# A change to a kernel

A Trainium2 kernel in Tile. Each change is traced through the code before it is run; then its result is given, and at the end why.

## The inputs

From the reference program:

~~~python
kernel_name = 'mk_gnn_preln_d1_gnn_r8_98e71b'
_drawn_inputs = setup_inputs
def setup_inputs(seed: int=0):
    np.random.seed(seed)
    _w = jnp.asarray
    def _rec_inputs():
        import jax
        import jax.numpy as jnp
        _gk = jax.random.key(seed)
        x = -0.0005121 + 1.001 * jax.random.normal(jax.random.fold_in(_gk, 1), (12500, 64), jnp.float32)
        _s = jax.random.randint(jax.random.fold_in(_gk, 2), (100000,), 0, 12500, jnp.int32)
        _d = jax.random.randint(jax.random.fold_in(_gk, 3), (100000,), 0, 12500, jnp.int32)
        _loop = jnp.arange(12500, dtype=jnp.int32)
        src = jnp.concatenate([_s, _d, _loop])
        dst = jnp.concatenate([_d, _s, _loop])
        _o = jnp.argsort(dst, stable=True)
        src = src[_o]
        dst = dst[_o]
        edge_weight1 = jax.random.uniform(jax.random.fold_in(_gk, 12), (212500, 1), jnp.float32, 0.0, 0.999999)
        return (x, src, dst, edge_weight1)
    x, src, dst, edge_weight1 = _rec_inputs()
    def _L0_gnn_setup():
        import jax, jax.numpy as jnp
        import numpy as np
        N_NODES = 6250
        N_EDGES = 100000
        NODE_NF = 64
        HIDDEN_NF = 128
        def _linear_params(key, fan_in, fan_out):
            kw, kb = jax.random.split(key)
            bound = 1.0 / np.sqrt(fan_in)
            W = jax.random.uniform(kw, (fan_in, fan_out), minval=-bound, maxval=bound, dtype=jnp.float32)
            b = jax.random.uniform(kb, (fan_out,), minval=-bound, maxval=bound, dtype=jnp.float32)
            return (W, b)
        key = jax.random.key(seed)
        ks = jax.random.split(key, 8)
        h = jax.random.normal(ks[0], (N_NODES, NODE_NF), dtype=jnp.float32)
        row = jax.random.randint(ks[1], (N_EDGES,), 0, N_NODES)
        col = jax.random.randint(ks[2], (N_EDGES,), 0, N_NODES)
        dist = jax.random.uniform(ks[3], (N_EDGES, 1), dtype=jnp.float32)
        eW1, eb1 = _linear_params(ks[4], 2 * NODE_NF + 1, HIDDEN_NF)
        eW2, eb2 = _linear_params(ks[5], HIDDEN_NF, HIDDEN_NF)
        nW1, nb1 = _linear_params(ks[6], HIDDEN_NF + NODE_NF, HIDDEN_NF)
        nW2, nb2 = _linear_params(ks[7], HIDDEN_NF, NODE_NF)
        return {'h': h, 'row': row, 'col': col, 'dist': dist, 'eW1': eW1, 'eb1': eb1, 'eW2': eW2, 'eb2': eb2, 'nW1': nW1, 'nb1': nb1, 'nW2': nW2, 'nb2': nb2}
    _L0_gnn_all = _L0_gnn_setup()
    _L0_gnn_in = {k: v for k, v in _L0_gnn_all.items() if k in ('eW1', 'eb1', 'eW2', 'eb2', 'nW1', 'nb1', 'nW2', 'nb2')}
    del _L0_gnn_all
    return {'x': x, 'src': src, 'dst': dst, 'edge_weight1': edge_weight1, 'L0_gnn_eW1': _L0_gnn_in['eW1'], 'L0_gnn_eb1': _L0_gnn_in['eb1'], 'L0_gnn_eW2': _L0_gnn_in['eW2'], 'L0_gnn_eb2': _L0_gnn_in['eb2'], 'L0_gnn_nW1': _L0_gnn_in['nW1'], 'L0_gnn_nb1': _L0_gnn_in['nb1'], 'L0_gnn_nW2': _L0_gnn_in['nW2'], 'L0_gnn_nb2': _L0_gnn_in['nb2']}
def setup_inputs(seed=0):
    import zlib
    import numpy as np
    out = dict(_drawn_inputs(seed))
    spreads = {}
    factors = {'edge_weight1': 43.543, 'L0_gnn_eb1': 2.706, 'L0_gnn_nb1': 4.602}
    for name, (base, spread) in spreads.items():
        noise = np.random.default_rng([zlib.crc32(name.encode()), seed]).standard_normal(out[name].shape)
        drawn = base * np.exp(spread * noise) if base else spread * noise
        out[name] = jnp.asarray(drawn.astype(out[name].dtype))
    for name, factor in factors.items():
        out[name] = (out[name] * factor).astype(out[name].dtype)
    return out
~~~

## The kernel

This version passes the check below. Parts that the changes do not touch are left out, as marked.

~~~python
import itertools
from contextlib import ExitStack
import concourse.bass as bass
import concourse.tile as tile
from concourse import mybir
from concourse._compat import with_exitstack
from concourse.masks import make_identity
F32 = mybir.dt.float32
F32R = mybir.dt.float32r
F16 = mybir.dt.float16
BF16 = mybir.dt.bfloat16
I32 = mybir.dt.int32
AF = mybir.ActivationFunctionType
OP = mybir.AluOpType
AX = mybir.AxisListType
PSUM = bass.MemoryType.PSUM
DRAM = bass.MemoryType.DRAM
P = 128
L = 125
# ... lines 20 to 26 left out
TB = BLK // P
PAIR = 2 * BLK
G = 4
W = 144
EPS = 1e-5
LEVELS = [(1, 18, 0), (1, 32, 0), (2, 57, 32), (2, 79, 96), (2, 100, 96), (2, 121, 128), (1, 133, 64), (1, 144, 64)]
LEVELS += [(1, 158, 32), (1, 168, 64), (1, 178, 96), (1, 188, 96), (1, 199, 64), (1, 208, 96)]
ENDS = [P * sum(n for n, _, _ in LEVELS[: w + 1]) for w in range(len(LEVELS))]
SURE = [end - spare for end, (_, _, spare) in zip(ENDS, LEVELS)]
# ... lines 36 to 48 left out
def tile_gnn(ctx: ExitStack, tc: tile.TileContext, x, src, dst, ew, eW1, eb1, eW2, eb2, nW1, nb1, nW2, nb2, out):
    nc = tc.nc
    N, D = x.shape
    H = eW2.shape[0]
    E = src.shape[0]
    assert D == 64 and H == P and N % L == 0
    NB = N // L
# ... lines 56 to 59 left out
    assert LEVELS[-1][1] == -(-E // BLK) and PAD < BLK and PAD % FEW == 0 and (-PAD) % HALF >= FEW
    const = ctx.enter_context(tc.tile_pool(name="const", bufs=1))
    dram = ctx.enter_context(tc.tile_pool(name="dram", bufs=1, space=DRAM))
    q = dram.tile([(NB * CAP + 1) * P, W], F32, name="q")
    zeros = const.tile([ZP, P * G * W // ZP], F32, name="zeros")
    nc.gpsimd.memset(zeros, 0.0)
    quads = q[: NB * ROWS, :].rearrange("(b s) w -> b (s w)", s=G * ROWS)
    fills = [
        (w, B, r)
        for w, (_, _, spare) in enumerate(LEVELS)
        for r in range(SURE[w], ENDS[w], P)
        for B in range(0, NB // G, ZB)
    ]
    ready_at = {w: FILL0 + FILL_EACH * i + FILL_LATE for i, (w, _, _) in enumerate(fills)}
    filled = {w: [] for w in ready_at}
    def fill(w, B, r):
        part = quads[B : B + ZB, r * G * W : min(r + P, ENDS[w]) * G * W].rearrange("b (r n) -> r b n", r=ZP)
        i = nc.scalar.dma_start(part, zeros[:, None, : part.shape[-1]].to_broadcast(list(part.shape))).ins
        for group in ("rows", "loads"):
            tc.declare_no_dep(i, group=group, reason="rows of ranks that lie before the empty slots")
        tc.add_to_no_dep_group(f"fills{w}", i)
        filled[w].append(i.name)
    def rows16(dma, to, of):
        for part in (slice(0, 112), slice(112, L)):
# ... lines 84 to 88 left out
    fp = feeding.enter_context(tc.tile_pool(name="fp", bufs=3, side="right"))
    fp1 = feeding.enter_context(tc.tile_pool(name="fp1", bufs=1, side="right"))
    lp = listing.enter_context(tc.tile_pool(name="lists", bufs=1, side="right"))
    xss = [fp1.tile([P, CH, D], F32, name=f"xs{i}") for i in range(3)]
    x0 = lp.tile([P, NE, D], F32, name="x0")
    srcR = lp.tile([NP, PAIR], I32, name="srcR")
    NT = -(-NP // HB)
    dstR = lp.tile([P, NT, 2, HALF], I32, name="dstR")
    firstR = lp.tile([P, NT], I32, name="firstR")
# ... lines 98 to 106 left out
    ones = const.tile([1, P], F32, name="ones")
    nc.vector.memset(ones, 1.0)
    warm = const.tile([1, 1], F32, name="warm")
# ... lines 110 to 115 left out
    nc.scalar.dma_start(three[0:2, :], rows_of(eW1[2 * D : 2 * D + 1, :], 2))
# ... lines 117 to 132 left out
    at = HB + NP - 1 - (NT - 1) * HB
# ... lines 134 to 137 left out
    ident = const.tile([P, P], F32, name="ident")
    make_identity(nc, ident)
    identb = const.tile([P, P], BF16, name="identb")
    nc.vector.tensor_copy(identb, ident)
    part_i = const.tile([P, 1], I32, name="part_i")
    nc.gpsimd.iota(part_i, pattern=[[0, 1]], base=0, channel_multiplier=1)
    part = const.tile([P, 1], F32, name="part")
    nc.vector.tensor_copy(part, part_i)
    part1 = const.tile([P, 1], F32, name="part1")
    nc.vector.tensor_scalar(part1, part, 1.0, None, op0=OP.add)
    nodes_i = const.tile([P, L], I32, name="nodes_i")
    nc.gpsimd.iota(nodes_i, pattern=[[1, L]], base=1, channel_multiplier=0)
    nodes1 = const.tile([P, L], F32, name="nodes1")
    nc.vector.tensor_copy(nodes1, nodes_i)
    diff = const.tile([P, P], I32, name="diff")
    nc.gpsimd.iota(diff, pattern=[[1, P]], base=0, channel_multiplier=-1)
    w1 = const.tile([P, 2, H], F32, name="w1")
    w1n = const.tile([P, H], F32, name="w1n")
# ... lines 156 to 161 stand in the diff
    nc.vector.scalar_tensor_tensor(same, plus, -float(HB), part, op0=OP.mult, op1=OP.add)
    row = const.tile([P, 2], F32, name="row")
    nc.vector.tensor_copy(row[:, 0:1], same)
    nc.vector.tensor_scalar(row[:, 1:2], plus, float(STEP), None, op0=OP.mult)
    nc.vector.tensor_scalar(plus, same, float(WL + 2), None, op0=OP.is_equal)
    nc.vector.scalar_tensor_tensor(same, plus, -1e6, same, op0=OP.mult, op1=OP.add)
    extras = [const.tile([P, 2, HALF], F32, name=f"extra{i}") for i in range(2)]
    for extra in extras:
        nc.vector.tensor_copy(extra, plus[:, :, None].to_broadcast([P, 2, HALF]))
    before = const.tile([P, P], BF16, name="before")
    nc.vector.tensor_scalar(before, diff, 0.5, float(G), op0=OP.is_gt, op1=OP.mult)
    since = const.tile([P, P], BF16, name="since")
    nc.vector.tensor_scalar(since, diff, 0.5, float(G), op0=OP.is_lt, op1=OP.mult)
    earlier = const.tile([P, TB, TB], BF16, name="earlier")
# ... lines 176 to 178 left out
    none = const.tile([P, NB], BF16, name="none")
    nc.vector.memset(none, 0.0)
    bad = const.tile([P, 2], F32, name="bad")
    nc.vector.memset(bad, 0.0)
    ta = dram.tile([P * NB, 2 * H], F32, name="ta")
    tb = dram.tile([P * NB, 2 * H], F32, name="tb")
    ews = dram.tile([2, NP, 2, 2, HALF], F32, name="ews")
    rowsD = const.tile([P, NT, 2, HALF], BF16, name="rowsD")
    tb0 = dram.tile([P * NE, 2 * H], F32, name="tb0")
    tb00 = dram.tile([P * G, 2 * H], F32, name="tb00")
    ta_buckets, tb_buckets = (t.rearrange("(l b) f -> l b f", b=NB) for t in (ta, tb))
    def product(s, hr, ps, tag, to):
        abs_ = []
        for a in range(2):
            half = slice(a * D, (a + 1) * D)
            ab = ps.tile([P, G // 2, H], F32, name="ab", tag=tag)
            for i in range(G // 2):
                nc.tensor.matmul(ab[:, i], hr[half, i, :], w1[half, s, :], start=True, stop=True)
            abs_.append(ab)
        to = to.rearrange("l (i a) k h -> l a k i h", a=2)
        for a in range(2):
            nc.scalar.copy(halves(to[:, a, 0]), abs_[a])
# ... lines 201 to 207 stand in the diff
    NW = 3
    wins = [const.tile([P, 2, 2, 2, H], F32, name=f"win{i}") for i in range(NW)]
    sels = [const.tile([P, P], BF16, name=f"sel{i}") for i in range(NW)]
    for win in wins:
        nc.vector.memset(win, 0.0)
    def last_rows_of(win):
        for a in range(2):
            at = a * HB + WL
            for g in range(2):
                nc.gpsimd.dma_start(win[at : at + 3, g, a], three2)
    for xs in xss:
        nc.gpsimd.memset(xs, 0.0)
    w2 = const.tile([P, H], F32, name="w2")
    w1g = const.tile([P, H], F32, name="w1g")
    w2n = const.tile([P, D], F32, name="w2n")
    nb1c = const.tile([P, 1], F32, name="nb1c")
    nb2b = const.tile([P, D], F32, name="nb2b")
    b2f = const.tile([P, G, H], F32, name="b2f")
    eb2r = b2f[0:1, 0, :]
    def later_weights():
        nc.gpsimd.dma_start(b2f[0:1], bass.AP(tensor=eb2.tensor, offset=eb2.offset, ap=[[0, 1], [0, G], [1, H]]))
        nc.gpsimd.dma_start(w2, eW2)
        nc.gpsimd.dma_start(w1g, nW1[D:, :])
        nc.gpsimd.dma_start(w2n, nW2)
        nc.gpsimd.dma_start(nb1c, bass.AP(tensor=nb1.tensor, offset=nb1.offset, ap=[[1, P], [1, 1]]))
        nc.gpsimd.dma_start(nb2b, rows_of(nb2, P))
        for a in range(2):
            nc.gpsimd.dma_start(w1n[a * D : (a + 1) * D, :], nW1[:D, :])
    out_rows = out.rearrange("(l b) d -> l b d", b=NB)
    def nodes_in(B, sb):
        b = B * G
# ... lines 239 to 265 stand in the diff
    ld = ctx.enter_context(tc.tile_pool(name="ld", bufs=3))
    wk = ctx.enter_context(tc.tile_pool(name="wk", bufs=2))
    cnt = ctx.enter_context(tc.tile_pool(name="cnt", bufs=1))
    qsp = ctx.enter_context(tc.tile_pool(name="qs", bufs=8))
    top = ctx.enter_context(tc.tile_pool(name="to", bufs=6))
    with ExitStack() as work:
        mm = work.enter_context(tc.tile_pool(name="mm", bufs=4, space=PSUM))
        p2p = work.enter_context(tc.tile_pool(name="p2", bufs=2, space=PSUM))
        sgp = work.enter_context(tc.tile_pool(name="sg", bufs=1, space=PSUM))
        work.enter_context(
            tc.manual_schedule(
# ... lines 277 to 285 stand in the diff
        nc.vector.tensor_scalar(zone, nodes1[:, :NB], -(0.5 + G / 2), 1.0 / G, op0=OP.add, op1=OP.mult)
        nc.vector.tensor_scalar(zone, zone, float(3 * 2**22), None, op0=OP.add)
        nc.vector.tensor_scalar(zone, zone, -float(3 * 2**22), None, op0=OP.add)
        nc.vector.scalar_tensor_tensor(zone, zone, float(ROWS * G - G), numbers, op0=OP.mult, op1=OP.add)
        nc.vector.tensor_copy(upto, zone)
        blk, lists, ranked, summed = {}, {}, {}, {}
        nblocks = -(-E // BLK)
        needed = [min(w for w, (_, end, _) in enumerate(LEVELS) if s < end) for s in range(nblocks)]
        def load_rows(s):
            if s < nblocks:
                p, g = s // 2, s % 2
                if s == 0:
# ... lines 298 to 306 left out
        def spread(s):
            if s < nblocks:
                p, g = s // 2, s % 2
                bc = mm.tile([P, HALF], F32, name="bc", tag="mm")
                nc.tensor.matmul(bc, sels[p % NW], rowsD[:, p // HB, g], start=True, stop=True)
                lists[s] = bc
        def load(s):
            if s < nblocks:
# ... lines 315 to 320 left out
                if g == 0:
                    of = identb[:, p % HB :: HB][:, :, None].to_broadcast([P, 2, HB])
                    nc.scalar.copy(sels[p % NW].rearrange("p (a m) -> p a m", a=2), of)
# ... lines 324 to 331 left out
        def count(s):
            if s >= nblocks:
                return
            for _ in before_count.pop(s, ()):
# ... lines 336 to 338 left out
            def picked():
                bc = lists.pop(s)
                nc.vector.scalar_tensor_tensor(halves(pick), bc, same, extras[p % 2][:, g], op0=OP.is_equal, op1=OP.add)
# ... lines 342 to 345 left out
            if n < BLK:
                nc.vector.memset(oh, 0.0)
                shape.append([n % P, 1, n // P])
            for k, m, at in shape:
                if k * m:
                    nc.vector.tensor_tensor(
                        oh[:k, at : at + m],
                        numbers[:k, None, :].to_broadcast([k, m, NB]),
                        mine[:k, at : at + m, None].to_broadcast([k, m, NB]),
                        op=OP.is_equal,
                    )
            each = wk.tile([P, NB], BF16, name="each")
            with nc.allow_low_precision("whole numbers up to eight"):
                nc.vector.tensor_reduce(each, oh.rearrange("p t b -> p b t"), AX.X, OP.add)
            spread(s)
            yield
            if s:
                counted(s - 1)
            nc.tensor.matmul(upto, before, each, start=False, stop=True, skip_group_check=True)
# ... lines 365 to 369 left out
            wide = [P, TB, TB]
            nc.vector.tensor_tensor(
                alike, mine[:, :, None].to_broadcast(wide), mine[:, None, :].to_broadcast(wide), op=OP.is_equal
            )
            nc.vector.tensor_tensor(terms[:, :, NB:], alike, earlier, op=OP.mult)
            yield
            nc.vector.tensor_tensor(terms[:, :, :NB], oh, upto[:, None, :].to_broadcast([P, TB, NB]), op=OP.mult)
            rank = wk.tile([P, TB], F32, name="rank")
            nc.vector.tensor_reduce(rank, terms, AX.X, OP.add)
            to = top.tile([P, TB], I32, name="to")
# ... lines 380 to 383 left out
            yield
        def counted(s):
            nc.tensor.matmul(upto, since, summed.pop(s), start=False, stop=True, skip_group_check=True)
            limits = [(SURE[w] + 0.1, OP.is_gt) for w in ready_at if s + 1 == ready_at[w]]
            closed = s + 1 == nblocks or needed[s + 1] != needed[s]
            if closed:
                limits.append((SURE[needed[s]] - 0.1, OP.is_lt))
            if s + 1 == nblocks:
                limits.append((ROWS + 0.1, OP.is_gt))
            for limit, op in limits:
                u = wk.tile([1, NB + 1], F32, name="u")
                nc.vector.tensor_tensor(u[:, :NB], upto[:1], zone[:1], op=OP.subtract)
                nc.vector.tensor_scalar(u[:, :NB], u[:, :NB], float(G * limit), None, op0=op)
                nc.vector.tensor_reduce(u[:, NB:], u[:, :NB], AX.X, OP.max)
# ... lines 398 to 403 stand in the diff
            n = min(BLK, E - s * BLK)
            nt = -(-n // P)
            two = [2 if G + t < nt else 1 for t in range(min(G, nt))]
            to = ranked.pop(s)
            places = locE[:, g * TB : (g + 1) * TB, p].rearrange("p (a i t) -> p i t a", a=2, i=2)
            for i in range(2):
                mine = [(t, k) for t, k in enumerate(two) if t // 2 == i]
                qp = mm.tile([P, 2, 2, H], F32, name="qp", tag="mm")
                for t, k in mine:
                    for v in range(2):
                        nc.tensor.matmul(
                            qp[:, t % 2, :k],
# ... lines 416 to 421 left out
                same = [(slice(0, 2), 2)] if mine == [(2 * i, 2), (2 * i + 1, 2)] else [
                    (slice(t % 2, t % 2 + 1), k) for t, k in mine
                ]
                for ts, k in same:
                    nc.scalar.copy(qs[:, ts, :k, :H], qp[:, ts, :k, :])
                for ts, k in same:
                    at = places[:, i, ts, :k]
                    nc.scalar.copy(qs[:, ts, :k, H:], at[:, :, :, None].to_broadcast(list(at.shape) + [W - H]))
                for a in range(2):
                    for t in range(2 * i, 2 * i + 2):
# ... lines 432 to 441 left out
                        tc.declare_no_dep(ins, group="rows", reason="each edge has a row of its own")
                        tc.declare_no_dep(ins, group="loads", reason="loaded ranks were full before")
                        for w in filled:
                            if s < ready_at[w]:
                                tc.declare_no_dep(ins, group=f"fills{w}", reason="ranks before the empty slots")
                            for zeroed in filled[w] if s >= ready_at[w] else []:
                                tc.add_manual_dep(ins, zeroed, AFTER)
                        tc.add_to_no_dep_group("rows", ins)
                        tc.add_to_no_dep_group(f"rows{needed[s]}", ins)
                        last_rows[s] = ins
                yield
        last_rows = {}
        def send_all(s0, s1):
            for s in range(s0, s1):
                load(s + 2)
                i, rest = divmod(s - FILL0, FILL_EACH)
                if rest == 0 and 0 <= i < len(fills):
                    fill(*fills[i])
# ... lines 460 to 465 stand in the diff
                    pending[needed[s]] -= 1
                    yield
        batches = [(w, B, n) for w, (n, _, _) in enumerate(LEVELS) for B in range(NB // G)]
# ... lines 469 to 475 stand in the diff
                return
            c, B, n = batches[i]
            assert not any(pending[: c + 1])
            at = B * G * ROWS + G * (ENDS[c] - n * P)
            qt = ld2.tile([P, G * most, W], F32, name="qt")
            ins = nc.sync.dma_start(
                qt[:, : G * n, :].rearrange("p j w -> p (j w)"),
                q[at : at + G * n * P, :].rearrange("(p j) w -> p (j w)", p=P),
            ).ins
            for later in range(c + 1, len(LEVELS)):
                tc.declare_no_dep(ins, group=f"rows{later}", reason="these ranks were full before")
            tc.add_manual_dep(ins, last_rows[LEVELS[c][1] - 1].name, AFTER)
            tc.add_to_no_dep_group("loads", ins)
            batch[c, B] = [qt, None, None]
            if c == len(LEVELS) - 1:
                node_in[B] = nodes_in(B, ndp[0])
        def fetch_a(i):
            if i >= len(batches):
                return
            c, B, n = batches[i]
            while B not in done_a:
                next(feed)
            a = lda.tile([P, G, 2 * H], F32, name="a")
            nc.sync.dma_start(a, ta_buckets[:, B * G : B * G + G])
            batch[c, B][1] = a
        def of(k):
            c, B, n, g = steps[k]
            return batch[c, B], [((g * G + t) % n * G + (g * G + t) // n, (g * G + t) // n) for t in range(G)]
        def s_turn(k):
            tops = st[k]["one"].rearrange("p g l -> p (g l)").bitcast(BF16)
            lr = mm.tile([L, G, P], F32, name="lr", tag="mm")
            for t in range(G):
                nc.tensor.matmul(lr[:, t, :], tops[:, 2 * t * L + 1 : 2 * (t + 1) * L : 2], identb, start=True, stop=True)
            st[k]["lr"] = lr
        def s_one_t(k):
            oneT = wk.tile([L, G, P], F32, name="oneT")
            nc.scalar.copy(halves(oneT), st[k].pop("lr"))
            st[k]["oneT"] = oneT
        def s_pt(k):
            (qt, a, _), tiles = of(k)
            oneT = st[k].pop("oneT")
            pt = mm.tile([P, G, P], F32, name="pt", tag="mm")
            for t, (j, _) in enumerate(tiles):
                nc.tensor.matmul(
                    pt[:, t, :], qt[:, j, :H], ident, is_transpose=True, start=t == 0, stop=False, skip_group_check=True
                )
            for b, same in itertools.groupby(range(G), lambda t: tiles[t][1]):
                same = list(same)
                cols = slice(same[0], same[-1] + 1)
                for i in range(2):
                    nc.tensor.matmul(
                        pt[:, cols, :],
                        halves(a[:L, b, i * H : (i + 1) * H]),
                        halves(oneT[:, cols, :]),
                        start=False,
                        stop=i == 1,
                        skip_group_check=True,
                    )
            e1 = wk.tile([P, G, P], F32, name="e1")
            nc.scalar.activation(e1, pt, AF.Silu)
# ... lines 536 to 542 stand in the diff
            c, B, n, g = steps[k]
            wide = [P, G // n, n, L]
            loc = qt[:, : G * n, H : H + 1].rearrange("p (j b) w -> p b j w", b=G)
# ... lines 546 to 552 stand in the diff
            st[k] = {"one": one}
        def s_bias(k):
            p2 = p2p.tile([P, G, H], F32, name="p2")
            nc.scalar.copy(p2, b2f)
            st[k]["p2"] = p2
        def s_p2(k):
            e1, p2 = st[k].pop("e1"), st[k].pop("p2")
            for t in range(G):
                nc.tensor.matmul(
                    p2[:, t, :], e1[:, t, :], w2, start=False, stop=t == G - 1, skip_group_check=True
                )
            e2 = wk.tile([P, G, H], F32, name="e2")
            nc.scalar.activation(e2, p2, AF.Silu)
            st[k]["e2"] = e2
        def s_seg(k):
            c, B, n, g = steps[k]
            item, tiles = of(k)
            if g == 0:
                item[2] = sgp.tile([P, G, L], F32, name="seg")
            e2, one = st[k].pop("e2"), st[k].pop("one")
            for t, (j, b) in enumerate(tiles):
                nc.tensor.matmul(item[2][:, b, :], e2[:, t, :], one[:, t, :], start=j < G, stop=j >= G * (n - 1))
        def s_add(k):
            c, B, n, g = steps[k]
            if g < n - 1:
                return
            v = aggT[:, B * G : B * G + G, :]
            seg = batch.pop((c, B))[2]
            if c == 0:
                nc.vector.tensor_copy(v, seg)
# ... lines 583 to 589 stand in the diff
        ]
        hooks = sum(1 for s in turn if s is None)
        def norm(xs, n):
            xs = xs[:, :n, :]
            wide = [P, n, D]
            mean = fp.tile([P, NE], F32, name="mean")[:, :n]
            nc.vector.tensor_reduce(mean, xs, AX.X, OP.add)
            nc.vector.tensor_scalar(mean, mean, 1.0 / D, None, op0=OP.mult)
            cen = fp1.tile([P, NE, D], F32, name="cen")[:, :n]
            nc.vector.tensor_tensor(cen, xs, mean[:, :, None].to_broadcast(wide), op=OP.subtract)
            nc.scalar.activation(xs, cen, AF.Square)
            yield
            var = fp.tile([P, NE], F32, name="var")[:, :n]
            nc.vector.tensor_reduce(var, xs, AX.X, OP.add)
            nc.vector.tensor_scalar(var, var, 1.0 / D, EPS, op0=OP.mult, op1=OP.add)
            nc.scalar.activation(var, var, AF.Sqrt)
            yield
            nc.vector.reciprocal(var, var)
            nc.vector.scalar_tensor_tensor(xs, cen, 0.0, var[:, :, None].to_broadcast(wide), op0=OP.max, op1=OP.mult)
            yield
        def turned(xs, g):
            ht = mm.tile([P, G // 2, P], F32, name="ht", tag="mm")
            for i in range(G // 2):
                nc.tensor.transpose(
                    ht[:, i, :], xs[:, g + 2 * i : g + 2 * i + 2, :].rearrange("p j d -> p (j d)"), ident
                )
            hr = fp.tile([P, G // 2, P], F32, name="hr")
            nc.scalar.copy(hr, ht)
            return hr
        def first_rows(g):
            hr = turned(x0, g)
            yield
            got = fp.tile([P, G, 2, H], F32, name="got", tag="rows")
            yield from product(1, hr, mm, "mm", got)
            yield
# ... lines 625 to 628 left out
            yield
        def loaded(b0, n, xs):
            for part_ in (slice(0, 112), slice(112, L)):
                nc.sync.dma_start(xs[part_, :n, :], x_rows[part_, b0 : b0 + n, :])
            yield
        def normed(b0, n, xs):
            yield from norm(xs, n)
            yield
            ready.add(b0)
        def products(b0, g, xs):
            assert b0 in ready
            b = b0 + g
            hr = turned(xs, g)
# ... lines 642 to 649 stand in the diff
            yield from product(1, hr, mm, "mm", got)
            yield
            nc.sync.dma_start(tb_buckets[:, b : b + G, :], got.rearrange("p g k h -> p g (k h)"))
            done_b.append(b // G)
            yield
        def turns(todo, width):
            todo, doing = [x if type(x) is tuple else (None, x) for x in todo], []
            while todo or doing:
                if todo and len(doing) < width and (todo[0][0] is None or todo[0][0] in ready):
                    doing.append(todo.pop(0)[1])
                for d in list(doing):
                    if next(d, 0) == 0:
                        doing.remove(d)
                    else:
                        yield
        def destinations():
            lim = lp.tile([P, NT], F32, name="lim")
            more = lp.tile([P, 1], F32, name="more")
# ... lines 668 to 671 left out
            nc.vector.tensor_scalar(
                more, row[:, 0:1], FIRST_PAIRS - 0.5, float((NE - G) * P), op0=OP.is_gt, op1=OP.mult
            )
            nc.vector.scalar_tensor_tensor(lim[:, 0:1], lim[:, 0:1], float(G * P - SPAN), more, op0=OP.add, op1=OP.add)
            yield
            nc.scalar.copy(f[:, 0], dstR[:, 0])
            yield
# ... lines 679 to 681 left out
            lot = mm.tile([1, NT, P], F32, name="lot", tag="mm")
            for T in range(NT):
                nc.tensor.transpose(lot[:, T, :], base[:, T : T + 1], ident)
            nc.vector.tensor_scalar(lo[:, :, 0], base, row[:, 1:2], None, op0=OP.add)
            nc.vector.tensor_scalar(lo[:, :, 1], lo[:, :, 0], float(2 * STEP), None, op0=OP.add)
            yield
            nc.scalar.copy(base_i.rearrange("p (t r) -> p t r", r=HB), lot[:, :, :HB])
            for T in range(NT):
                if T:
                    nc.scalar.copy(f[:, T], dstR[:, T])
                nc.vector.tensor_tensor(
                    rowsD[:, T], f[:, T], lo[:, T, :, None].to_broadcast([P, 2, HALF]), op=OP.subtract
                )
                yield
        def sources(h):
            of = slice(h * BLK, (h + 1) * BLK)
            nc.scalar.copy(sf[:, of], srcR[:, of])
            yield
            nc.vector.tensor_scalar(t[:, of], sf[:, of], 0.5 - NB / 2, 1.0 / NB, op0=OP.add, op1=OP.mult)
            nc.vector.tensor_scalar(t[:, of], t[:, of], float(3 * 2**22), None, op0=OP.add)
            nc.vector.tensor_scalar(t[:, of], t[:, of], -float(3 * 2**22), None, op0=OP.add)
            yield
            nc.vector.scalar_tensor_tensor(sf[:, of], t[:, of], -float(NB), sf[:, of], op0=OP.mult, op1=OP.add)
            yield
            for v, to in ((sf, bkt), (t, locE)):
                for k0 in range(h * TB, (h + 1) * TB, 4):
                    tr = mm.tile([P, 4, NP], F32, name="tr", tag="mm")
                    for k in range(4):
                        nc.tensor.transpose(tr[:, k, :], v[:, (k0 + k) * P : (k0 + k + 1) * P], ident[:NP, :NP])
                    nc.scalar.add(to[:, k0 : k0 + 4, :], tr, 1.0 if to is locE else 0.0)
                    yield
        def edge_weights():
            nc.scalar.copy(halves(ewH), ewR)
# ... lines 715 to 717 left out
            yield
        def checks():
            ends = lp.tile([P, 2, 2 * NT], F32, name="ends")
            fv, low = f.rearrange("p t g e -> p (t g) e"), lo.rearrange("p t g -> p (t g)")
            for i, (op, sign, limit) in enumerate(((OP.max, 1.0, WL - 0.5), (OP.min, -1.0, 0.5))):
                for j in range(2 * NT):
                    nc.vector.tensor_reduce(ends[:, i, j : j + 1], fv[:, j : j + 1, :], AX.X, op)
                    yield
                nc.vector.tensor_tensor(ends[:, i, :], ends[:, i, :], low, op=OP.subtract)
                nc.vector.tensor_scalar(ends[:, i, :], ends[:, i, :], sign, limit, op0=OP.mult, op1=OP.is_gt)
                yield
            nc.vector.tensor_reduce(bad[:, 0:1], ends.rearrange("p i g -> p (i g)"), AX.X, OP.max)
            yield
        def groups():
# ... lines 732 to 735 left out
            for i, b0 in enumerate(starts):
                if i + 2 < len(starts):
                    todo.append((b0, loaded(*of[i + 2])))
# ... lines 739 to 743 left out
        with listing:
# ... lines 745 to 766 left out
            for _ in range(2):
                p2 = p2p.tile([P, G, H], F32, name="p2")
                nc.tensor.matmul(p2, ones, b2f[0:1], start=True, stop=True)
                nc.scalar.copy(b2f, p2)
            for _ in count0:
                pass
            for _ in range(2):
                list(todo.pop(0))
# ... lines 775 to 777 left out
            for i, _ in enumerate(send_all(0, 2 * FIRST)):
                for _ in range(2 if i < PIECES else 4):
                    next(feed, None)
        aggp = ctx.enter_context(tc.tile_pool(name="aggp", bufs=1))
        aggT = aggp.tile([P, NB, L], F32, name="aggT")
        ld2 = work.enter_context(tc.tile_pool(name="ld2", bufs=NQ))
        lda = work.enter_context(tc.tile_pool(name="lda", bufs=NA))
        ones_ = work.enter_context(tc.tile_pool(name="ones", bufs=NO))
        ndp = []
        pieces = send_all(2 * FIRST, nblocks)
        LEAD = 3 * PIECES
        total = PIECES * (nblocks - 2 * FIRST)
        goal_of = lambda w: min(PIECES * (LEVELS[w][1] - 2 * FIRST) + LEAD, total)
        for done in range(1, goal_of(0) + 1):
            next(pieces)
            for _ in range(3):
# ... lines 794 to 805 stand in the diff
        now = PLAN_FETCH
# ... lines 807 to 814 stand in the diff
                    while len(marks) > 1 and at >= marks[1][0]:
                        marks.pop(0)
                    (t0, n0), (t1, n1) = (marks * 2)[:2]
                    goal = n0 + (n1 - n0) * (at + 1 - t0) / max(t1 - t0, 1)
                    if ndp:
                        goal = n1 if at + 1 == t1 else n0
                    while done < total and (done + 1 <= goal + 0.001 or ndp and sent - now < PLAN_AHEAD):
                        next(pieces, None)
                        done += 1
                        now = max(now + PLAN_PIECE, sent - PLAN_ROOM)
                        sent = max(sent, now) + PLAN_SENT
                        sent_by[done] = sent
                    at += 1
                    for _ in range(2):
                        if not ndp and next(feed, 0) == 0:
                            feeding.close()
                            for name, bufs in (("nd_in", NQ + 2), ("nd", 2)):
                                ndp.append(work.enter_context(tc.tile_pool(name=name, bufs=bufs, side="right")))
                    if tails and next(tails[0], 0) == 0:
                        tails.pop(0)
                else:
                    f, ahead = s
                    if 0 <= k + ahead < len(steps):
                        f(k + ahead)
# ... lines 839 to 853 stand in the diff
        with tc.tile_pool(name="fin", bufs=2) as fin, tc.tile_pool(name="fps", bufs=4, space=PSUM) as fps:
            for B in range(NB // G):
                for _ in nodes(B, *nodes_in(B, fin), fps, fin, "fps"):
                    pass
def general_sums(tc, N, E, NB, H, src, dst, ew, ta, tb, aggT, w1d_row, eb1, w2, ident, ones, eb2r, part):
    nc = tc.nc
    NR = -(-(N + P) // P)
    ET = E // P
    with ExitStack() as ctx:
        gd = ctx.enter_context(tc.tile_pool(name="gd", bufs=1, space=DRAM))
        gc = ctx.enter_context(tc.tile_pool(name="gc", bufs=1))
        gw = ctx.enter_context(tc.tile_pool(name="gw", bufs=1))
        gp = ctx.enter_context(tc.tile_pool(name="gp", bufs=1, space=PSUM))
        sums = gd.tile([NR * P, H], F32, name="sums")
# ... lines 868 to 873 left out
        nc.sync.dma_start(
            sums.rearrange("(p r) d -> p r d", r=NR), zero[:, None, :].to_broadcast([P, NR, H])
        )
        diff = gc.tile([P, P], I32, name="diff")
        nc.gpsimd.iota(diff, pattern=[[1, P]], base=0, channel_multiplier=-1)
        before = gc.tile([P, P], F32, name="before")
        nc.vector.tensor_scalar(before, diff, 0.0, None, op0=OP.is_lt)
        spare = gc.tile([P, 1], F32, name="spare")
        nc.vector.tensor_scalar(spare, part, float(N), None, op0=OP.add)
        def tile_of(at, n):
            col = lambda v: v[bass.ds(at, n)].rearrange("(p o) -> p o", o=1)
            si = gw.tile([P, 1], I32, name="si")
            nc.sync.dma_start(si[:n], col(src))
            di = gw.tile([P, 1], I32, name="di")
# ... lines 888 to 892 left out
            nc.vector.tensor_tensor(pre[:n], pre[:n], eb1b[:n], op=OP.add)
            for k, (idx, table) in enumerate(((si, ta[:]), (di, tb[:]))):
# ... lines 895 to 901 left out
                nc.vector.tensor_tensor(got[:n, :H], got[:n, :H], got[:n, H:], op=OP.add)
                nc.vector.tensor_tensor(pre[:n], pre[:n], got[:n, :H], op=OP.add)
# ... lines 904 to 906 left out
            nc.tensor.transpose(srow[:n, :n], sf[:n].to_broadcast([n, n]), ident[:n, :n])
            same = gw.tile([P, P], F32, name="same")
            nc.vector.tensor_tensor(same[:n, :n], srow[:n, :n], sf[:n].to_broadcast([n, n]), op=OP.is_equal)
            scr = gw.tile([P, P], F32, name="scr")
            nc.vector.tensor_tensor(scr[:n, :n], same[:n, :n], before[:n, :n], op=OP.mult)
            off = gw.tile([P, 1], F32, name="off")
            nc.vector.tensor_reduce(off[:n], scr[:n, :n], AX.X, OP.max)
# ... lines 914 to 916 left out
            ti = gw.tile([P, 1], I32, name="gti")
            nc.vector.tensor_tensor(ti[:n], to[:n], sf[:n], op=OP.add)
            pt = gp.tile([P, P], F32, name="gpt")
            nc.tensor.transpose(pt[:, :n], pre[:n], ident[:n, :n])
            e1 = gw.tile([P, P], F32, name="ge1")
            nc.scalar.activation(e1[:, :n], pt[:, :n], AF.Silu)
# ... lines 923 to 926 left out
            nc.scalar.activation(e2[:n], p2[:n], AF.Silu)
            ps = gp.tile([P, H], F32, name="gps")
            nc.tensor.matmul(ps[:n], same[:n, :n], e2[:n], start=True, stop=True)
            add = gw.tile([P, H], F32, name="gadd")
            nc.scalar.copy(add[:n], ps[:n])
            nc.gpsimd.indirect_dma_start(
                out=sums[:],
                out_offset=bass.IndirectOffsetOnAxis(ap=ti[:n, :], axis=0),
                in_=add[:n],
                in_offset=None,
                compute_op=OP.add,
# ... lines 938 to 942 left out
        for b in range(NB):
            sb = gw.tile([L, H], F32, name="sb")
            nc.sync.dma_start(sb, sums[: NB * L, :].rearrange("(l b) d -> l b d", b=NB)[:, b, :])
            tp = gp.tile([P, L], F32, name="tp")
            nc.tensor.transpose(tp, sb, ident[:L, :L])
            nc.scalar.copy(aggT[:, b, :], tp)
# ... lines 949 to 953 left out
def kernel(**inputs):
# ... lines 955 to 961 left out
    for name in _INS:
        a = _np.ascontiguousarray(inputs[name])
        arrays[f"in_{name}_dram"] = a
        args.append(nc.dram_tensor(f"in_{name}_dram", a.shape, _mybir.dt.from_np(a.dtype), kind="ExternalInput").ap())
    for i, (shape, dtype) in enumerate(_OUTS):
        dt = _mybir.dt.from_np(_np.dtype(dtype))
        args.append(nc.dram_tensor(f"out_{i}_dram", shape, dt, kind="ExternalOutput").ap())
# ... lines 969 to 972 left out
~~~

## The check

Each version is built for the chip and then run in the instruction-level simulator with its race detector on. The run must end, and the outputs must be finite and agree with the reference within bounds. A version can fail by a data race, a semaphore race, a deadlock, NaN or inf, wrong values, a read of memory that it has not written, or a refusal by the build. The simulator fills memory that was never written with NaN and refuses most reads of bytes that still belong to an earlier tile. Tile gives a tile its slot at its first write; tiles of one tag take their slots in the order in which the code first writes them, while other ready work may be reordered; a deadlock over slots is found when the kernel is built.

## Change 1, to the kernel above

~~~diff
--- before.py
+++ after.py
@@ -156,6 +156,7 @@
     for a in range(2):
         half = slice(a * D, (a + 1) * D)
         nc.gpsimd.dma_start(w1[half, :, :], eW1[: 2 * D, :].rearrange("(s k) f -> k s f", s=2))
+    flag_i = const.tile([1, 1], I32, name="flag_i")
     same = const.tile([P, 1], F32, name="same")
     plus = const.tile([P, 1], F32, name="plus")
     nc.vector.tensor_scalar(plus, part, HB - 0.5, None, op0=OP.is_gt)
@@ -201,7 +202,7 @@
         yield
         for a in range(2):
             nc.vector.tensor_tensor(to[:, a, 1], abs_[a], to[:, a, 0], op=OP.subtract)
-    hd = dram.tile([P, NB // 2, P], F32, name="hd")
+    own = dram.tile([P, NB // G, G * L], F32, name="own")
     bkt = const.tile([P, 2 * TB, NP], BF16, name="bkt")
     locE = const.tile([P, 2 * TB, NP], BF16, name="locE")
     base_i = const.tile([1, NT * HB], I32, name="base_i")
@@ -239,27 +240,31 @@
         xr = sb.tile([L, G, D], F32, name="xr")
         rows16(nc.sync.dma_start, xr, x_rows[:, b : b + G, :])
         nc.gpsimd.tensor_tensor(xr, xr, nb2b[:L, None, :].to_broadcast([L, G, D]), op=OP.add)
-        hr = sb.tile([P, G // 2, P], F32, name="hrn")
-        nc.sync.dma_start(hr, hd[:, b // 2 : b // 2 + G // 2, :])
-        return xr, hr
-    def nodes(B, xr, hr, ps, sb, tag):
+        zo = sb.tile([P, G * L], F32, name="zo")
+        nc.sync.dma_start(zo, own[:, B, :])
+        return xr, zo
+    def nodes(B, xr, zo, ps, sb, tag, bank=None, then=()):
         b = B * G
-        zs = sb.tile([P, 2, G // 2, L], F32, name="zs")
-        z = [ps.tile([P, G // 2, L], F32, name="z", tag=tag) for _ in range(2)]
-        for a in range(2):
-            nc.tensor.matmul(z[a], w1g, aggT[:, b + a : b + G : 2, :], start=True, stop=False)
-        for a in range(2):
-            half = slice(a * D, (a + 1) * D)
-            nc.tensor.matmul(z[a], w1n[half, :], hr[half, :, :L], start=False, stop=True)
-        for a in range(2):
-            nc.scalar.activation(zs[:, a], z[a], AF.Silu, bias=nb1c)
+        sums = aggT[:, b : b + G, :].rearrange("p t l -> p (t l)")
+        zs = sb.tile([P, G, L], F32, name="zs")
+        zsv = zs.rearrange("p t l -> p (t l)")
+        if bank is not None:
+            nc.tensor.matmul(bank, w1g, sums, start=False, stop=True, skip_group_check=True)
+            nc.scalar.activation(zsv, bank, AF.Silu, bias=nb1c)
+        else:
+            z = ps.tile([P, G * L], F32, name="z", tag=tag)
+            nc.tensor.matmul(z, w1g, sums, start=True, stop=True)
+            nc.vector.tensor_tensor(zo, z, zo, op=OP.add)
+            nc.scalar.activation(zsv, zo, AF.Silu, bias=nb1c)
         yield
         o = ps.tile([L, G, D], F32, name="o", tag=tag)
         for t in range(G):
-            nc.tensor.matmul(o[:, t, :], zs[:, t % 2, t // 2, :], w2n, start=True, stop=True)
+            nc.tensor.matmul(o[:, t, :], zs[:, t, :], w2n, start=True, stop=True)
         yield
         os_ = sb.tile([L, G, D], F32, name="os")
         nc.vector.tensor_tensor(os_, o, xr, op=OP.add)
+        for more in then:
+            nc.vector.tensor_copy(bank, more())
         yield
         rows16(nc.sync.dma_start, out_rows[:, b : b + G, :], os_)
     NQ, NA, NO = 4, 3, 5
@@ -277,9 +282,10 @@
                 engines={mybir.EngineType.PE, mybir.EngineType.DVE, mybir.EngineType.Activation, mybir.EngineType.SP}
             )
         )
-        misc = sgp.tile([P, 2 * NB + L], F32, name="misc")
-        upto, numbers, spots = misc[:, :NB], misc[:, NB : 2 * NB], misc[:, 2 * NB :]
-        nc.tensor.matmul(upto, before, none, start=True, stop=True)
+        misc = sgp.tile([P, G * P], F32, name="misc")
+        upto, numbers, spots = misc[:, :NB], misc[:, NB : 2 * NB], misc[:, 2 * NB : 2 * NB + L]
+        bank = misc[:, : G * L]
+        nc.tensor.matmul(misc, before, none[:, 0:1].to_broadcast([P, G * P]), start=True, stop=True)
         nc.vector.tensor_scalar(numbers, nodes1[:, :NB], -1.0, None, op0=OP.add)
         nc.vector.tensor_copy(spots, nodes1)
         zone = const.tile([P, NB], F32, name="zone")
@@ -398,6 +404,14 @@
                 nc.vector.tensor_tensor(bad[:1, 1:2], bad[:1, 1:2], u[:, NB:], op=OP.add)
             if closed and LEVELS[needed[s]][2]:
                 nc.vector.scalar_tensor_tensor(upto, zone, float(G * ENDS[needed[s]]), upto, op0=OP.add, op1=OP.max)
+        def flagged():
+            s = wk.tile([P, 1], F32, name="s")
+            nc.vector.tensor_tensor(s, bad[:, 0:1], bad[:, 1:2], op=OP.add)
+            turned_ = mm.tile([1, P], F32, name="turned", tag="mm")
+            nc.tensor.transpose(turned_, s, ident)
+            m = wk.tile([1, 1], F32, name="m")
+            nc.vector.tensor_reduce(m, turned_, AX.X, OP.max)
+            nc.vector.tensor_copy(flag_i, m)
         def send(s):
             p, g = s // 2, s % 2
             win, pick = blk.pop(s)
@@ -460,6 +474,7 @@
                 for j, _ in enumerate(itertools.zip_longest(send(s), count(s + 1))):
                     if s + 1 == nblocks and j == 1:
                         counted(s)
+                        flagged()
                     pending[needed[s]] -= j == PIECES - 1
                     yield
                 if s + 1 == nblocks:
@@ -469,7 +484,8 @@
         steps = [(w, B, n, g) for w, B, n in batches for g in range(n)]
         PIECES = 1 + TB // G
         pending = [needed.count(w) for w in range(len(LEVELS))]
-        batch, st = {}, {}
+        batch, st, fetched = {}, {}, []
+        final = (len(LEVELS) - 1) * (NB // G)
         most = max(n for _, _, n in batches)
         def fetch(i):
             if i >= len(batches):
@@ -536,7 +552,10 @@
             st[k]["e1"] = e1
             c, B, n, g = steps[k]
             if g == n - 1:
-                fetch(c * (NB // G) + B + NQ)
+                i = c * (NB // G) + B
+                while len(fetched) <= i + NQ and (len(fetched) < final or i + 3 >= final):
+                    fetched.append(0)
+                    fetch(len(fetched) - 1)
                 fetch_a(c * (NB // G) + B + NA)
         def s_one(k):
             (qt, _, _), tiles = of(k)
@@ -546,7 +565,7 @@
             one = ones_.tile([P, G, L], F32, name="one")
             nc.vector.tensor_tensor(
                 one.rearrange("p (b j) l -> p b j l", j=n),
-                spots[:, None, None, :].to_broadcast(wide),
+                (spots if c < len(LEVELS) - 1 else nodes1)[:, None, None, :].to_broadcast(wide),
                 loc[:, tiles[0][1] : tiles[0][1] + G // n].to_broadcast(wide),
                 op=OP.is_equal,
             )
@@ -583,7 +602,10 @@
             else:
                 nc.vector.tensor_tensor(v, v, seg, op=OP.add)
             if c == len(LEVELS) - 1:
-                tails.append(nodes(B, *node_in.pop(B), mm, ndp[1], "mm"))
+                if B == 0:
+                    nc.vector.tensor_copy(bank, node_in[0][1])
+                then = [lambda: node_in[B + 1][1]] if B + 1 < NB // G else []
+                tails.append(nodes(B, *node_in[B], mm, ndp[1], "mm", bank, then))
         tails, node_in = [], {}
         turn = [
             (s_pt, 1), (s_add, -2), None, (s_bias, 1), (s_p2, 0), (s_one, 3), None, (s_turn, 2), (s_one_t, 2), None, (s_seg, -1), None,
@@ -642,8 +664,15 @@
             yield
             rows_a = fp.tile([P, G, 2, H], F32, name="rows_a", tag="rows")
             yield from product(0, hr, mm, "mm", rows_a)
-            nc.sync.dma_start(hd[:, b // 2 : (b + G) // 2, :], hr)
-            yield
+            zos = fp1.tile([P, G * L], F32, name=f"zos{b // G % 2}")
+            zo = [mm.tile([P, G // 2, L], F32, name="zo", tag="mm") for _ in range(2)]
+            for a in range(2):
+                half = slice(a * D, (a + 1) * D)
+                nc.tensor.matmul(zo[a], w1n[half, :], hr[half, :, :L], start=True, stop=True)
+            for a in range(2):
+                nc.scalar.copy(zos.rearrange("p (i a l) -> p i a l", a=2, l=L)[:, :, a], zo[a])
+            yield
+            nc.sync.dma_start(own[:, b // G, :], zos)
             nc.sync.dma_start(ta_buckets[:, b : b + G, :], rows_a.rearrange("p g k h -> p g (k h)"))
             done_a.append(b // G)
             got = fp.tile([P, G, 2, H], F32, name="got", tag="rows")
@@ -794,12 +823,13 @@
                 next(feed, None)
         for i in range(NQ):
             fetch(i)
+            fetched.append(i)
             if i < NA:
                 fetch_a(i)
         first = -3
         marks = [(0, goal_of(0))]
         for w in range(1, len(LEVELS)):
-            start = w * (NB // G) - NQ
+            start = w * (NB // G) - (NQ if w < len(LEVELS) - 1 else 3)
             by = sum(x[2] for x in batches[: start + 1]) - 2
             marks.append((hooks * (by - first), goal_of(w)))
         opens = [PIECES * (end - 2 * FIRST) for _, end, _ in LEVELS]
@@ -807,8 +837,9 @@
         sent_by = {n + 1: PLAN_SENT * (n + 1 - opens[0]) for n in range(done)}
         sent = sent_by[done]
         at = 0
-        for k in range(first, len(steps) + 2):
-            for s in turn:
+        ending = [(s_add, -2), (s_seg, -1), None, None, (s_add, -1), None, None]
+        for k in range(first, len(steps) + 1):
+            for s in turn if k < len(steps) else ending:
                 if s is None:
                     w, _, n, g = steps[min(max(k, 0), len(steps) - 1)]
                     now = max(now, sent_by[opens[w]] + PLAN_FETCH) + PLAN_STEP[n] / hooks
@@ -839,15 +870,6 @@
         for t in tails:
             for _ in t:
                 pass
-    flag_i = const.tile([1, 1], I32, name="flag_i")
-    with tc.tile_pool(name="fl", bufs=1) as fl, tc.tile_pool(name="flp", bufs=1, space=PSUM) as flp:
-        fp = flp.tile([1, P], F32, name="fp")
-        s = fl.tile([P, 1], F32, name="s")
-        nc.vector.tensor_tensor(s, bad[:, 0:1], bad[:, 1:2], op=OP.add)
-        nc.tensor.transpose(fp, s, ident)
-        m = fl.tile([1, 1], F32, name="m")
-        nc.vector.tensor_reduce(m, fp, AX.X, OP.max)
-        nc.vector.tensor_copy(flag_i, m)
     flag = nc.values_load(flag_i[0:1, 0:1], min_val=0, max_val=1000)
     with tc.If(flag > 0):
         general_sums(tc, N, E, NB, H, src, dst, ew, ta, tb, aggT, eW1[2 * D : 2 * D + 1, :], eb1, w2, ident, ones, eb2r, part)
~~~

### Trace

1. Hunks in order.
- `flag_i` [1,1] I32 is declared earlier in `const`.
- DRAM `hd` is replaced by `own` [128, 25, 500] (NB = 12500/125 = 100, G = 4).
- `nodes_in` loads `zo` [128,500] from `own`. `nodes` accumulates into `bank`, or in the fallback adds `z + zo`; `then` reseeds `bank`.
- `misc` grows to [128,512] fp32, `bank = misc[:, :500]`, and the opening matmul covers 512 columns.
- New `flagged()`: a [1,128] PSUM tile of tag "mm", tiles `s` and `m` in `wk`.
- `flagged()` is called after the last `counted(s)`.
- New `fetched` and `final = 13*25 = 325`.
- `s_pt` fetches through a while loop.
- `s_one` uses `nodes1` (SBUF) instead of `spots` on the last level.
- `s_add` seeds `bank` at B = 0 and passes `then`.
- `products` computes `zo` (tag "mm"), copies it to `zos0/1`, stores `own`.
- `fetched.append(i)`; the last mark moves by one batch; the loop is one trip shorter with `ending`.
- The flag block with pools `fl`, `flp` is removed.

2. Space and operands. `misc` is 512×4 = 2048 bytes, one bank as before. PSUM holds mm 4 + p2 2 + misc 1 + seg 1 = 8 banks. N = 512 and N = 500 are within the matmul limit. The opening matmul's moving operand is a step-0 broadcast of a bf16 column; the Trainium skill does not say whether the builder accepts that on TensorE. `tensor_tensor(zo, z, zo)` has one PSUM input. SBUF: `zos0/1` add 2×2000 bytes while feeding. `zo` is 2000 bytes against `hrn` 1024, times NQ+2 = 6 buffers, so +5856 bytes. The total cannot be formed because several constants stand in lines left out.

3. Does the seeded matmul add or overwrite? The Trainium skill, "PSUM — Partial Sum Buffer", states that VectorE writes leave the written-bits alone, and a matmul without `first_mm` adds where the bit is set. `matmul(misc, before, ..., start=True)` writes all 512 columns on 128 partitions with zeros, so every bit is set. The later `upto` matmuls use `start=False`. `seg` is a separate tile in its own bank. So `matmul(bank, w1g, sums, start=False)` adds onto the copied seed.

4. Layout of the seed. `turned` puts bucket g+2i+a in `hr[half a, i]`. The copy writes `"p (i a l)"` at `[:, :, a]`, so t = 2i+a, matching `sums` in `(t l)` order and `zs[:, t, :]`. The two `zo[a]` come from different row halves and go to separate tiles, hence separate banks. All 500 columns of `zos` are written before the store. `own[:, B]` is read in `nodes_in` on the last level, after feeding has closed (`ndp[0]` must exist).

5. Is `bank` overwritten while `upto`, `numbers`, `spots` are still needed? The seed at B = 0 destroys columns 0–499. Steps: levels weigh 1,1,2×4,1×8 = 18, so 450 steps; the last level is k = 425..449, with batch = k − 100. The seed is `s_add(425)` at trip 427. The last `spots` read is `s_one(424)` at trip 421. `upto` and `numbers` are last used in `count` and `counted` of the final block, and `fetch(325)` asserts `not any(pending[: c + 1])`, so those are all traced earlier. Tile orders the write after those reads.

6. Fetch loop. `fetched` starts at length 4. For i = 0 it fetches 4. For i = 320 it fetches 324, length 325. For i = 321: 325 < 325 is false and 324 ≥ 325 is false, so nothing. For i = 322 it fetches 325 and 326; for i = 323 it fetches 327; for i = 349, `fetch(353)` returns early. `fetch(325)` runs in `s_pt(422)` at trip 421; its first use `s_one(425)` is at trip 422, in time. The mark: start = 322, `by` = 350+73−2 = 421, so the sends finish at the last hook of trip 420 at the latest, before the assert.

7. Order of seed, matmul and reseed. `turn` has four hooks per trip and a tail needs four `next` calls. Trip 427: seed, tail 0 appended, hook 1 does matmul and activation, hook 2 the `o` matmuls, hook 3 `os_` and the reseed, hook 4 the store and pop. Trip 428 starts tail 1 on the reseeded bank. Trip 450 (`ending`): `s_add(448)` appends tail 23, `s_seg(449)` takes the single `seg` slot after it was read, two hooks, `s_add(449)` appends tail 24, then two hooks finish tail 23 with its reseed. Tail 24 runs in the closing loop, whose head is left out.

8. Which `B` does the lambda see? `B` is a local of each `s_add` call, so `node_in[B + 1]` is the next batch. `node_in[1]` was filled at trip 421, and entries are no longer popped. For B = 24, `then` is empty.

9. Slots of `nd_in` (6 per tag). `nodes_in(B')` is traced at trip B'+420, first in the trip, and needs the slot of B'−6. `zo(B'−6)` is read in tail B'−7 at trip B'+420, hook 3, later in trace order. `xr(B'−6)` is read by tail B'−6 at trip B'+421, also later, and this timing is unchanged by the diff. Can the SP queue blocked on that slot starve the tail? The loads behind it are the same batch's `zo`, then `a`, `qt`, `xr` and `zo` for later batches, and the stores of `os`. With B' = 10 at trip 430: SP needs `xr(4)`, read at trip 431 hook 3. Before that point the other engines run `s_pt(432)` (batch 332), whose `a` was fetched at `s_pt(429)`, trip 428, and `s_one(434)` (batch 334), whose `qt` was fetched at trip 429. Both precede the block. `os(4)` needs the slot of `os(2)`, stored at trip 429, which is issued earlier. No cycle forms.

10. `flagged()`. `bad[:, 0:1]` comes from `checks`, and `bad[:1, 1:2]` gets its last add in the `counted(s)` just before. Both columns were memset. The transpose of [128,1] into [1,128] has the same form as the removed one. It takes one "mm" slot at j == 1 and frees it through a VectorE reduce that waits only on that transpose. At that time `send` holds at most the just-issued `qp`, drained by ScalarE copies traced earlier. `flag_i` is written inside `work` and read by `values_load` afterwards. The removed pools carried no wait that another reader needs.

11. "mm" slots in `products`. `product` yields between the ScalarE copies and the subtracts, then finishes before `zo` is allocated. Both `zo` tiles are written and copied with no yield between, and `hr` in SBUF stays live for `product(1)`. Two extra slots are therefore held only briefly. The `zos` tags alternate, and the store follows one yield later, so a reuse two groups on comes after the DMA in trace order provided the interleave width, left out, is small.

12. Weighing. No fault was found on the printed lines. The riskiest new access is `matmul(bank, ..., start=False)` on a VectorE seed that aliases `upto`. It is closed by the 512-column `start=True` matmul on `misc`, by the `c < len(LEVELS) - 1` switch to `nodes1`, and by the assert in `fetch`. The remaining risks are possible rather than shown: a build refusal over SBUF space or the broadcast operand, then a slot deadlock. The forecast is that the version passes.

Verdict before the run: it passes the check (chance of passing: 72 in 100).

### Result

The version passed the check. It also gave the right result on a Trainium2 chip.

## Why change 1 passed

A near version failed with a data race:

~~~text
PsumBankConflict: PSUM bank conflict (core 0): PE WRITE(zo_678) and the earlier PE WRITE(zo_678) both use PSUM bank 0, partitions 0-31, and nothing orders them: the earlier instruction is PE instruction #107 and engine PE is only synchronized with PE instructions through #100. PSUM collision: two Tensor Engine matmuls from different row tiles (stationary operands at SBUF partitions 0 and 64, tiling mode 64x128) write the same PSUM bank quadrant (partitions 0-127 and 0-127) without ordering. The PE array runs different row tiles of one tiling mode concurrently; on trn2 this is NRT error 1004 (PSUM_COLLISION) at 4 or more fp32 columns per matmul and silently wrong sums at 1-2 columns.
[cut]
~~~

From that version to this one:

~~~diff
--- before.py
+++ after.py
@@ -666,9 +666,10 @@
             yield from product(0, hr, mm, "mm", rows_a)
             zos = fp1.tile([P, G * L], F32, name=f"zos{b // G % 2}")
-            zo = mm.tile([P, G // 2, 2, L], F32, name="zo", tag="mm")
+            zo = [mm.tile([P, G // 2, L], F32, name="zo", tag="mm") for _ in range(2)]
             for a in range(2):
                 half = slice(a * D, (a + 1) * D)
-                nc.tensor.matmul(zo[:, :, a], w1n[half, :], hr[half, :, :L], start=True, stop=True)
-            nc.scalar.copy(zos, zo.rearrange("p i a l -> p (i a l)"))
+                nc.tensor.matmul(zo[a], w1n[half, :], hr[half, :, :L], start=True, stop=True)
+            for a in range(2):
+                nc.scalar.copy(zos.rearrange("p (i a l) -> p i a l", a=2, l=L)[:, :, a], zo[a])
             yield
             nc.sync.dma_start(own[:, b // G, :], zos)
~~~

The easiest place to break is the new pair of matmuls in `products`: `w1n[half, :]` and `hr[half, :, :L]` with `half = slice(a * D, (a + 1) * D)`, so the operands start at SBUF partitions 0 and 64, two row tiles. The Trainium skill, "PSUM — Partial Sum Buffer", states that different row tiles may not write one bank at the same time and that software has to keep them apart. The message states the same rule.

The line that keeps it right is `zo = [mm.tile([P, G // 2, L], F32, name="zo", tag="mm") for _ in range(2)]`. Each half gets its own live tile of 2×125×4 = 1000 bytes, in a bank of its own.

The near version used one tile `[P, G // 2, 2, L]`, 2000 bytes, and wrote `zo[:, :, a]`. Both row tiles landed in bank 0, which gives the two `PE WRITE(zo_678)` with stationary operands at partitions 0 and 64. Disjoint columns did not help. The kernel before the change avoided this with two `z` tiles in `nodes`, and `product` does it with two `ab` tiles.

The other risk, `matmul(bank, w1g, sums, start=False)` on a VectorE seed, holds because the 512-column `start=True` matmul on `misc` sets every written-bit.

The trace in hindsight. Step 4 decided it: the two `zo[a]` "go to separate tiles, hence separate banks"; step 3 closed the seed. Step 12 ranked the seed as riskiest and left out the row-tile pair that broke the near version.

Step 7's order of seed, matmul and reseed holds on a recount: the four hooks of `ending` finish tail 23 with its reseed before tail 24 starts. Step 7 is false in saying that the head of the closing loop "is left out": the last hunk prints `for t in tails:` and `for _ in t:`, which run tail 24 to its end.

Step 11 rested on left-out lines (the interleave width), and step 2 on unprinted constants. The pass settles the SBUF space, the step-0 broadcast operand of the `misc` matmul, which also ran right on the chip, and the slot deadlock.

To carry over. When a change adds matmuls of one tiling mode that write the same PSUM partitions from operands starting at different SBUF partitions (0 and 64 here), check that each row tile writes its own PSUM tile, or that something orders the writes. Separate columns of one bank are not enough.
